# A change to a kernel

A Trainium2 kernel in raw Bass. Each change is traced through the code before it is run; then its result is given, and at the end why.

## The inputs

The reference program's inputs, by name, type and shape:

~~~text
x: float32 [6250, 128]
src: int32 [100000]
dst: int32 [100000]
L0_gnn_W: float32 [128, 128]
L0_gnn_att_src: float32 [8, 16]
L0_gnn_att_dst: float32 [8, 16]
L0_gnn_bias: float32 [128]
L0_gnn_bn_gamma: float32 [128]
L0_gnn_bn_beta: float32 [128]
L1_gnn_W: float32 [128, 128]
L1_gnn_b: float32 [128]
L1_gnn_gamma: float32 [128]
L1_gnn_beta: float32 [128]
L2_gnn_W_pre: float32 [256, 128]
L2_gnn_b_pre: float32 [128]
L2_gnn_W_post: float32 [1664, 128]
L2_gnn_b_post: float32 [128]
L2_gnn_W_lin: float32 [128, 128]
L2_gnn_b_lin: float32 [128]
L2_gnn_gamma: float32 [128]
L2_gnn_beta: float32 [128]
L3_gnn_W_l: float32 [128, 128]
L3_gnn_b_l: float32 [128]
L3_gnn_W_r: float32 [128, 128]
L3_gnn_b_r: float32 [128]
L3_gnn_att: float32 [128]
L3_gnn_bias: float32 [128]
~~~

## The kernel

This version passes the check below. Parts that the changes do not touch are left out, as marked.

~~~python
import concourse.bass as bass
from concourse import mybir
from contextlib import ExitStack
import math
F32, I32, BF16 = mybir.dt.float32, mybir.dt.int32, mybir.dt.bfloat16
ALU, ACT, AX = mybir.AluOpType, mybir.ActivationFunctionType, mybir.AxisListType
P = 128
D = 128
N = 6250
E = 100000
TILES = -(-N // P)
LAST = N - (TILES - 1) * P
CHUNKS = -(-E // P)
FULL = E // P
TAIL = E - FULL * P
GROUP = 8
GROUPS = -(-(CHUNKS + TILES - 1) // GROUP)
STEPS = GROUPS * GROUP
IT = -(-(STEPS + GROUP) // P)
SPAD = IT * P
SLOTS = GROUP * P
BIG = 1e38
HEADS, HF = 8, 16
# ... lines 24 to 31 left out
TG = 7
# ... lines 33 to 35 left out
    def sb(name, shape, dt):
        g[name] = ctx.enter_context(nc.sbuf_tensor(name, shape, dt))
# ... lines 38 to 41 left out
    sb("iota_col", [P, 1], F32)
    sb("ones", [P, P], F32)
    sb("mhalf", [P, P], F32)
    sb("loc", [P, SPAD], F32)
    sb("loc_end", [P, SPAD], F32)
# ... lines 47 to 66 left out
def wait(eng, sem, value):
    if isinstance(value, int) and value <= 0:
        return
    eng.wait_ge(sem, value)
def wait_alone(eng, sem, value, stood):
    if isinstance(value, int) and value <= 0:
        return
    eng.wait_ge(sem, value)
    if not isinstance(value, int):
        eng.sem_inc(stood, 1)
# ... lines 77 to 95 left out
def load_tiles(nc, engine, row, lo, n, top=TILES - 1):
# ... lines 97 to 102 left out
        self.nc, self.ctx, self.prefix, self.all = nc, ctx, prefix, []
# ... lines 104 to 114 left out
        def sb(name, shape, dt):
            return ctx.enter_context(nc.sbuf_tensor(name, shape, dt))
        sem = Semaphores(nc, ctx, "")
# ... lines 118 to 126 left out
        before = sb("before", [P, IT, SPAD], BF16)
# ... lines 128 to 249 left out
                def then(ins):
                    step(ins)
                    dve.wait_ge(v_done, n[0])
# ... lines 253 to 279 left out
                V.tensor_copy(g["iota_col"][:], intp[:, 0:1]).then_inc(consts, 1)
# ... lines 281 to 334 left out
                    V.tensor_scalar(g["loc_end"][:, cols], ps_t[:, 1, 0:P], -1.0, None, ALU.add)
# ... lines 336 to 376 left out
def norm_matmul(nc, g, name, H, W, NC, evacuate, loads=(), stores=(), column=None):
# ... lines 378 to 380 left out
    with ExitStack() as ctx:
        sem = Semaphores(nc, ctx, name)
        SQ = ctx.enter_context(nc.sbuf_tensor(name + "_sq", [P, 2, TG, D], F32))
# ... lines 384 to 406 left out
        with nc.Block() as block:
# ... lines 408 to 461 left out
            def _(dve):
# ... lines 463 to 465 left out
                for j in range(NG + 3):
# ... lines 467 to 472 left out
                    if 0 <= i < NG:
                        dve.wait_ge(squared, i + 1)
                        V.tensor_reduce(var[:, tiles(i)], SQ[:, i % 2], AX.X, ALU.add).then_inc(var_done, 1)
# ... lines 476 to 494 left out
def node_matmul(nc, g, name, SRC, W, NC, evacuate, loads=()):
    per = 512 // NC
    banks = [(u, min(per, TG - u)) for u in range(0, TG, per)]
    with ExitStack() as ctx:
        sem = Semaphores(nc, ctx, name)
# ... lines 500 to 505 left out
        stood = sem("_stood")
# ... lines 507 to 514 left out
        with nc.Block() as block:
# ... lines 516 to 520 left out
            def _(pool):
                def body(i):
                    wait_alone(pool, turned, i, stood)
                    pool.tensor_copy(STG[:], SRC[:, bass.ds(i * TG, TG), :]).then_inc(staged, 1)
                groups(pool, body)
            @block.tensor
            def _(pe):
                if loads:
                    pe.wait_ge(loaded, 16 * len(loads))
                def body(i):
# ... lines 531 to 534 left out
                    wait(pe, taken, i)
# ... lines 536 to 542 left out
            def _(act):
                def body(i):
                    wait_alone(act, turned, i + 1, stood)
                    nc.scalar.copy(HT[:, 0:4, :], TP[:, 0, :].rearrange("p (u n) -> p u n", n=P))
                    nc.scalar.copy(HT[:, 4:TG, :], TP[:, 1, 0:(TG - 4) * P].rearrange("p (u n) -> p u n", n=P)).then_inc(ht_in, 1)
                groups(act, body)
            @block.vector
            def _(dve):
                if loads:
                    dve.wait_ge(loaded, 16 * len(loads))
                def body(i):
                    wait(dve, taken, i)
# ... lines 555 to 562 left out
def batch_norm(nc, g, name, U, H, gamma, beta):
    with ExitStack() as ctx:
        sem = Semaphores(nc, ctx, name)
        SQ = ctx.enter_context(nc.sbuf_tensor(name + "_sq", [P, TILES, D], F32))
# ... lines 567 to 579 left out
        stood = sem("_stood")
        with nc.Block() as block:
# ... lines 582 to 594 left out
                        nc.tensor.matmul(out, g["ones"][:], A[:, bass.ds(t, 1), :].rearrange("p o d -> p (o d)"), start=start, stop=False)
# ... lines 596 to 608 left out
                    nc.tensor.matmul(out, g["ones"][0:LAST, :], A[0:LAST, TILES - 1, :],
                                     start=False, stop=True).then_inc(summed, 1)
# ... lines 611 to 613 left out
            def _(act):
                def square(i):
                    wait_alone(act, centred, i + 1, stood)
                    nc.scalar.activation(SQ[:, bass.ds(i * TG, TG), :], U[:, bass.ds(i * TG, TG), :], ACT.Square).then_inc(squared, 1)
# ... lines 618 to 620 left out
            def _(dve):
                V = nc.vector
                n = [0]
                def then(ins):
                    n[0] += 1
                    ins.then_inc(stat, 1)
                    dve.wait_ge(stat, n[0])
                dve.wait_ge(summed, 1)
                then(V.tensor_scalar(mean[:], PM[:, 0:D], 1.0 / N, None, ALU.mult))
                with dve.Fori(0, NG) as i:
                    group = U[:, bass.ds(i * TG, TG), :]
                    V.tensor_tensor(group, group, per_feature(mean[:], TG), ALU.subtract).then_inc(centred, 1)
# ... lines 633 to 646 left out
        self.eng, self.sem, self.n = eng, sem, before
    def then(self, ins):
        ins.then_inc(self.sem, 1)
        self.n = self.n + 1
        self.eng.wait_ge(self.sem, self.n)
def gather_step(g, pool, table, out, step, gathered):
    pool.indirect_dma_start(out=out, out_offset=None, in_=table,
                            in_offset=bass.IndirectOffsetOnAxis(ap=g["src_idx"][:, step:step + 1], axis=0)).then_inc(gathered, 16)
def onehot_rows(nodes, loc, k):
    return (nodes[:].unsqueeze(1).to_broadcast([P, GROUP, P]),
            loc[:, bass.ds(k * GROUP, GROUP)].unsqueeze(2).to_broadcast([P, GROUP, P]))
class SoftmaxParts:
    def __init__(self, nc, g, ctx, name, heads, ACC, scaled, onehot_type=F32):
        self.nc, self.g, self.heads, self.ACC = nc, g, heads, ACC
        self.scaled = scaled
        self.changes = GROUP + len(scaled)
        def sb(n, shape, dt=F32):
            return ctx.enter_context(nc.sbuf_tensor(name + n, shape, dt))
        self.sem = sem = Semaphores(nc, ctx, name)
        self.LR = sb("LR", [P, 2, SLOTS], BF16)
        self.MS = sb("MS", [heads, 2, SLOTS], BF16)
# ... lines 668 to 674 stand in the diff
        self.fac = sb("fac", [heads, 1])
        self.OH = sb("OH", [heads, P])
        self.LOC = sb("LOC", [P, 4, GROUP])
        self.DG = sb("DG", [heads, heads + 1])
        self.rest = sb("rest", [P, 1])
        self.R = sb("R", [P, heads])
        self.ET = ctx.enter_context(nc.psum_tensor(name + "ET", [heads, SLOTS], F32))
        self.SB = ctx.enter_context(nc.psum_tensor(name + "SB", [P, 512], F32))
        self.OUT = ctx.enter_context(nc.psum_tensor(name + "OUT", [P, 3, 512], F32))
        self.RP = self.SB[:, 256:256 + heads + 1]
        self.gathered = g["gathered"]
        self.base = g["rows_gathered"][:]
        self.locrow_in = [sem(f"locrow_in{b}") for b in range(2)]
        self.masks_in = [sem(f"masks_in{b}") for b in range(2)]
# ... lines 689 to 696 stand in the diff
        self.scores, self.scores_done = self.ET, self.et_done
        self.r_done = sem("r_done")
        self.p_done = sem("p_done")
        self.mm_done = sem("mm_done")
        self.acc_done = sem("acc_done")
        self.maxima_step = sem("maxima_step")
        self.factor_step = sem("factor_step")
        self.loc_in = sem("loc_in")
    def gathers(self, pool, table, G, rows, used, per=1):
        for k in range(GROUPS):
            b = k % 4
            wait(pool, used, per * (k - 3))
            for s in range(GROUP):
                gather_step(self.g, pool, table[:, :], G[:, b, s, 0:rows], k * GROUP + s, self.gathered[b])
    def rows_in(self, sp):
        def locrow(k, c):
            sp.dma_start(self.LR[:, c, :], self.g["row_loc"][bass.ds(k * SLOTS, SLOTS)].partition_broadcast(P)).then_inc(self.locrow_in[c], 16)
        def body(k, i, b):
            c = b % 2
            wait(sp, self.st_done, k - 1)
            locrow(k, c)
            wait(sp, self.drop_done, k - 1)
            for t, row in ((self.MS, "row_start"), (self.ME, "row_end")):
                sp.dma_start(t[:, c, :], self.g[row][bass.ds(k * SLOTS, SLOTS)].partition_broadcast(self.heads)).then_inc(self.masks_in[c], 16)
        in_groups_of_four(sp, body)
# ... lines 722 to 754 stand in the diff
        self.nc.scalar.copy(self.LOC[:, b, :], self.g["loc"][:, bass.ds(k * GROUP, GROUP)]).then_inc(self.loc_in, 1)
    def factor(self, act, k):
        wait_alone(act, self.drop_done, k + 1, self.stood)
        self.nc.scalar.activation(self.fac[:], self.drop[:], ACT.Exp).then_inc(self.fac_done, 1)
    def factor_diagonal(self, dve, k):
        dve.wait_ge(self.fac_done, k + 1)
        h = self.heads
# ... lines 762 to 765 left out
    def read_factors(self, dve, k):
        V, h = self.nc.vector, self.heads
# ... lines 768 to 781 left out
    def additions(self, dve, k, tiles, between):
        V, ACC, R, h = self.nc.vector, self.ACC, self.R, self.heads
# ... lines 784 to 795 left out
        AC = ACC.shape[2]
        for s, t in enumerate(tiles):
            dst = ACC[:, bass.ds(t, 1), :].rearrange("p o c -> p (o c)")
            dve.wait_ge(self.acc_done, done + len(self.scaled) + s)
            V.tensor_tensor(dst, dst, self.OUT[:, s // 3, (s % 3) * AC:(s % 3 + 1) * AC], ALU.add).then_inc(self.acc_done, 1)
            for work in between[s * len(between) // GROUP:(s + 1) * len(between) // GROUP]:
                work()
    def results_read(self, pe, k, last=GROUP - 1):
        wait(pe, self.acc_done, self.changes * k + 1 - (GROUP - 1 - last) if not is_first(k) else 0)
    def close(self, dve):
        dve.wait_ge(self.acc_done, self.changes * GROUPS + 1)
    def finish(self):
        self.sem.clear()
        for b in range(4):
            self.g["rows_gathered"][b] += 16 * GROUP * (GROUPS // 4)
def gat_pass(nc, g, table, destination, ACC):
    heads, hd, AC = HEADS, HF, ACC.shape[2]
    WC = D + heads
    with ExitStack() as ctx:
        def sb(n, shape, dt=F32):
            return ctx.enter_context(nc.sbuf_tensor("e0_" + n, shape, dt))
        parts = SoftmaxParts(nc, g, ctx, "e0_", heads, ACC, (slice(0, D), slice(D, WC)), BF16)
        sem = parts.sem
        G = sb("G", [P, 4, GROUP, WC])
        S = sb("S", [P, 2, GROUP, P])
        APART = sb("APART", [P, GROUP, P])
        Z = sb("Z", [P, GROUP, heads])
        exact = sb("exact", [P, TILES, heads])
        split = sb("split", [P, TILES, 3, heads], BF16)
# ... lines 825 to 831 stand in the diff
        dp_done = sem("dp_done")
# ... lines 833 to 839 stand in the diff
        rh_done = sem("rh_done")
        with nc.Block() as block:
            @block.gpsimd
            def _(pool):
                parts.gathers(pool, table, G, WC, rh_done, 4)
            @block.sync
            def _(sp):
                parts.rows_in(sp)
            @block.scalar
# ... lines 849 to 855 stand in the diff
                    wait_alone(act, s_done, k, parts.stood)
                    for s in range(GROUP):
                        ins = nc.scalar.activation(APART[:, s, :], g["iota_row"][:], ACT.Square,
                                                   bias=parts.LOC[:, b, s:s + 1], scale=-1.0)
                    ins.then_inc(apart_done, 1)
                    wait_alone(act, apart_done, k + 1, parts.stood)
                    wait_alone(act, parts.mm_done, k - 1, parts.stood)
                    nc.scalar.activation(S[:, b % 2], APART[:], ACT.Relu, bias=g["ones"][:, 0:1], scale=-1.0).then_inc(s_done, 1)
                def body(k, i, b):
# ... lines 865 to 871 stand in the diff
            def _(dve):
                V = nc.vector
                c = Count(dve, split_done, 0)
                c.then(V.tensor_copy(split[:, :, 0, :], destination))
                c.then(V.tensor_tensor(exact[:], destination, split[:, :, 0, :], ALU.subtract))
                c.then(V.tensor_copy(split[:, :, 1, :], exact[:]))
# ... lines 878 to 899 stand in the diff
                        dve.wait_ge(parts.gathered[b], parts.base[b] + 16 * GROUP * (i + 1))
                        dve.wait_ge(dp_done, k + 1)
                    else:
                        dve.wait_ge(summed, 3 * k + part)
                    V.tensor_tensor(Z[:], Z[:] if part else G[:, b, :, D:D + heads], dp_view[:, :, part, :],
                                    ALU.add).then_inc(summed, 1)
                def scores(k, b):
                    dve.wait_ge(summed, 3 * k + 3)
                    V.scalar_tensor_tensor(SC[:, b % 2], Z[:], SLOPE, Z[:], ALU.mult, ALU.max).then_inc(score, 1)
                def previous(k, b, between=()):
                    before = None if is_first(k) else k - 1
                    tiles = parts.tiles_of(dve, before)
                    differences(k, b)
                    parts.factor_diagonal(dve, k)
                    parts.accumulate(dve, before, tiles,
                                     [lambda part=part: weighted_rows(k, b, part) for part in range(4)] + list(between))
                    parts.read_factors(dve, k)
                def body(k, i, b):
                    between = []
                    if not is_last(k):
                        nxt = (k + 1, i + (b + 1) // 4, (b + 1) % 4)
                        between += [lambda part=part: score_sums(*nxt, part) for part in range(3)]
                        between.append(lambda: scores(k + 1, b + 1))
                    if is_first(k):
                        for work in between:
                            work()
                    else:
# ... lines 927 to 933 stand in the diff
                in_groups_of_four(dve, body)
                previous(GROUPS - 1, 3)
                parts.accumulate(dve, GROUPS - 1, parts.tiles_of(dve, GROUPS - 1))
                parts.close(dve)
            @block.tensor
            def _(pe):
                def destinations(k, b, tiles):
                    pe.wait_ge(parts.st_done, k + 1)
                    for s, t in enumerate(tiles):
                        ins = nc.tensor.matmul(dp_view[:, s], parts.ST[:, b % 2, s * P:(s + 1) * P],
                                               split[:, bass.ds(t, 1)].rearrange("p o c h -> p (o c h)"), start=True, stop=True)
                    ins.then_inc(dp_done, 1)
                def tiles_of(k):
                    return load_tiles(nc, mybir.EngineType.PE, g["tile_row"], k * GROUP, GROUP)
                def sums(k, b):
                    pe.wait_ge(s_done, k + 1)
                    for s in range(GROUP):
                        if s % 3 == 0:
                            last = min(s + 2, GROUP - 1)
                            pe.wait_ge(rh_done, 4 * k + last // 2 + 1)
                            parts.results_read(pe, k, last)
                        ins = nc.tensor.matmul(parts.OUT[:, s // 3, (s % 3) * AC:(s % 3 + 1) * AC], S[:, b % 2, s, :],
# ... lines 956 to 962 stand in the diff
                        tiles = tiles_of(k + 1)
                    pe.wait_ge(score, k + 1)
                    for s in range(GROUP):
                        ins = nc.tensor.transpose(parts.ET[:, s * P:(s + 1) * P], SC[:, b % 2, s, :], g["eye"][:])
                    ins.then_inc(parts.et_done, 1)
                    if not is_last(k):
                        destinations(k + 1, b + 1, tiles)
                    if not is_first(k):
                        parts.factor_of_nodes(pe, k - 1)
                        sums(k - 1, b + 3)
                    wait_alone(pe, parts.cm_done, k + 1, parts.stood)
                    for s in range(GROUP):
                        ins = nc.tensor.transpose(stab[:, s, :], parts.CM[:, s * P:(s + 1) * P], g["eye"][0:heads, 0:heads])
# ... lines 976 to 980 left out
def gatv2_pass(nc, g, table, minus_xr, ACC, att):
    AC = D + 1
    HALF = GROUP // 2
    with ExitStack() as ctx:
        def sb(n, shape, dt=F32):
            return ctx.enter_context(nc.sbuf_tensor("v_" + n, shape, dt))
        sem = Semaphores(nc, ctx, "v_")
        G = sb("G", [P, 4, GROUP, AC + 1])
        XR = sb("XR", [P, TILES, 3, D], BF16)
        LR = sb("LR", [P, 2, SLOTS], BF16)
        ST = sb("ST", [P, 2, SLOTS], BF16)
        MS = sb("MS", [GROUP, 2, P], BF16)
        ME = sb("ME", [GROUP, 2, P], BF16)
# ... lines 994 to 996 left out
        S = sb("S", [P, 2, GROUP, P])
        RH = sb("RH", [P, GROUP, AC])
        PW = sb("PW", [P, GROUP])
        R = sb("R", [P, 2, GROUP])
# ... lines 1001 to 1007 left out
        CM = sb("CM", [GROUP, P])
        DIF = sb("DIF", [GROUP, P])
        PR = sb("PR", [GROUP, P])
        drop = sb("drop", [GROUP, 1])
# ... lines 1012 to 1016 left out
        ROWS = ctx.enter_context(nc.psum_tensor("v_ROWS", [P, 512], F32))
        nodes, weights = NODES[:, 0:P], NX[:, 0:GROUP]
        scores, factors = ROWS[0:GROUP, 0:P], ROWS[:, P:P + GROUP]
        last_row, before = ROWS[0:1, 160:160 + GROUP], ROWS[0:GROUP, 192:193]
        gathered = g["gathered"]
        base = g["rows_gathered"][:]
        locrow_in = [sem(f"locrow_in{c}") for c in range(2)]
# ... lines 1024 to 1027 left out
        stood = sem("stood")
        st_done = sem("st_done")
# ... lines 1030 to 1040 left out
        cm_done = sem("cm_done")
# ... lines 1042 to 1057 left out
        with nc.Block() as block:
            @block.gpsimd
            def _(pool):
                pool.memset(G[:, :, :, 0:1], 1.0).then_inc(start, 1)
                for k in range(GROUPS):
                    b = k % 4
                    wait(pool, rh_done, GROUP * (k - 3))
# ... lines 1065 to 1067 left out
            def _(sp):
# ... lines 1069 to 1072 left out
                def body(k, i, b):
                    c = b % 2
                    wait(sp, st_done, k - 1)
                    sp.dma_start(LR[:, c, :], g["row_loc"][bass.ds(k * SLOTS, SLOTS)].partition_broadcast(P)).then_inc(locrow_in[c], 16)
                    wait(sp, drop_done, k - 1)
                    for t, row in ((MS, "row_start"), (ME, "row_end"), (MF, "row_first")):
                        sp.dma_start(t[:, c, :], g[row][bass.ds(k * SLOTS, SLOTS)].rearrange("(s e) -> s e", e=P)).then_inc(masks_in[c], 16)
                in_groups_of_four(sp, body)
            @block.scalar
            def _(act):
                for j in range(PARTS):
                    tiles = slice(j * per, (j + 1) * per)
                    nc.scalar.copy(XR[:, tiles, 0, :], minus_xr[:, tiles, :]).then_inc(split_step, 1)
                    act.wait_ge(acc_done, j + 1)
                    nc.scalar.copy(XR[:, tiles, 1, :], minus_xr[:, tiles, :]).then_inc(split_step, 1)
                def destinations(k, h):
                    wait_alone(act, nx_done, 2 * k + h + 1, stood)
                    wait_alone(act, lz_done, 2 * (k - 1) + h + 1, stood)
                    nc.scalar.copy(NXS[:, half(h)], NX[:]).then_inc(nxs_done, 1)
                def exponentials(k):
                    wait_alone(act, drop_done, k + 1, stood)
                    nc.scalar.activation(fac[:], drop[:], ACT.Exp).then_inc(fac_done, 1)
                    wait_alone(act, dif_done, k + 1, stood)
                    nc.scalar.activation(PR[:], DIF[:], ACT.Exp).then_inc(pr_done, 1)
                def weighted_rows(k, b):
                    wait_alone(act, weights_done, k + 1, stood)
                    nc.scalar.copy(PW[:], weights).then_inc(pw_done, 1)
                    wait_alone(act, pw_done, k + 1, stood)
                    for s in range(GROUP):
                        wait_alone(act, mm_done, GROUP * (k - 1) + s + 1, stood)
                        nc.scalar.activation(RH[:, s, :], G[:, b, s, 0:AC], ACT.Copy, scale=PW[:, s:s + 1]).then_inc(rh_done, 1)
# ... lines 1104 to 1113 left out
            def _(dve):
                V = nc.vector
                V.memset(state[:, 0:1], -BIG).then_inc(start, 1)
# ... lines 1117 to 1122 left out
                for j in range(PARTS):
                    tiles = slice(j * per, (j + 1) * per)
                    dve.wait_ge(split_step, 2 * j + 1)
                    V.tensor_tensor(minus_xr[:, tiles, :], minus_xr[:, tiles, :], XR[:, tiles, 0, :], ALU.subtract).then_inc(acc_done, 1)
# ... lines 1127 to 1129 left out
                V.memset(ACC[:], 0.0).then_inc(acc_done, 1)
                dve.wait_ge(whole_in, 32)
                V.tensor_scalar(others[:], first[:], g["iota_col"][:], None, ALU.not_equal).then_inc(start, 1)
                dve.wait_ge(start, 7)
                def node_slots(i, b):
                    c = b % 2
                    dve.wait_ge(locrow_in[c], 16 * (2 * i + b // 2 + 1))
                    V.tensor_scalar(ST[:, c, :], LR[:, c, :], g["iota_col"][:], None, ALU.is_equal).then_inc(st_done, 1)
                def node_slots_ahead(i, b):
                    node_slots(i + (b + 2) // 4, (b + 2) % 4)
# ... lines 1140 to 1152 left out
                def onehots(k, b):
                    wait(dve, mm_done, GROUP * (k - 1))
                    V.tensor_tensor(S[:, b % 2], *onehot_rows(nodes, g["loc"], k), ALU.is_equal).then_inc(s_done, 1)
                def over_steps(k, i, b):
# ... lines 1157 to 1163 left out
                    V.tensor_tensor_scan(out=state[:, lo + 1:lo + 1 + GROUP], data0=whole[:, bass.ds(k * GROUP, GROUP)], data1=last_row,
                                         initial=state[:, lo:lo + 1], op0=ALU.add, op1=ALU.max).then_inc(state_done, 1)
# ... lines 1166 to 1291 left out
def sum_pass(nc, g, table, ACC):
    name = "s_"
    AC = D + 1
    PER = 3
    with ExitStack() as ctx:
        sem = Semaphores(nc, ctx, name)
        G = ctx.enter_context(nc.sbuf_tensor(name + "G", [P, 2, GROUP, AC], F32))
        S = ctx.enter_context(nc.sbuf_tensor(name + "S", [P, 2, GROUP, P], F32))
# ... lines 1300 to 1303 left out
        stood = sem("p_stood")
# ... lines 1305 to 1309 left out
        with nc.Block() as block:
# ... lines 1311 to 1340 left out
            def _(pe):
                pe.wait_ge(start, 1)
                def body(k, i, b):
                    wait(pe, acc_done, 1 + GROUP * (k - 1) if not isinstance(k, int) or k >= 2 else 0)
# ... lines 1345 to 1354 left out
def moments_pass(nc, g, table, ACC):
    name = "m_"
    Q = 4
    with ExitStack() as ctx:
        def sb(n, shape, dt=F32):
            return ctx.enter_context(nc.sbuf_tensor(name + n, shape, dt))
        sem = Semaphores(nc, ctx, name)
        G = sb("G", [P, Q, GROUP, D])
        SQ = sb("SQ", [P, GROUP, D])
        S = sb("S", [P, 2, GROUP, P])
        SE = sb("SE", [P, 2, GROUP, P])
        MS = sb("MS", [P, 2, SLOTS], BF16)
        MN = sb("MN", [P, SLOTS], BF16)
        XT = sb("XT", [P, 2, 2, SLOTS])
# ... lines 1369 to 1375 left out
        stood = sem("p_stood")
# ... lines 1377 to 1381 left out
        sq_done = sem("sq_done")
# ... lines 1383 to 1386 left out
        with nc.Block() as block:
            @block.gpsimd
            def _(pool):
                for k in range(GROUPS):
                    wait(pool, step_done, (k - Q + 1) * GROUP)
# ... lines 1392 to 1394 left out
            def _(sp):
                def body(k, i, b):
                    wait(sp, scanned, 2 * (k - 1))
                    sp.dma_start(MS[:, b % 2, :], g["row_start"][bass.ds(k * SLOTS, SLOTS)].partition_broadcast(P)).then_inc(masks_in[b % 2], 16)
                in_groups_of_four(sp, body)
            @block.scalar
            def _(act):
                def minus_masks(k, i, b):
                    wait_alone(act, masks_in[b % 2], 16 * (2 * i + b // 2 + 1), stood)
                    wait_alone(act, scanned, 2 * k - 1, stood)
                    nc.scalar.activation(MN[:], MS[:, b % 2, :], ACT.Copy, scale=-1.0).then_inc(mn_done, 1)
                def back(k, i, b):
                    wait_alone(act, gathered[b], base[b] + 16 * GROUP * (i + 1), stood)
                    wait_alone(act, step_done, k * GROUP, stood)
                    nc.scalar.activation(SQ[:], G[:, b], ACT.Square).then_inc(sq_done, 1)
                    for q in range(4):
                        wait_alone(act, bk_done, 4 * k + q + 1, stood)
                        if q >= 2:
                            wait_alone(act, step_done, k * GROUP + 2 * (q - 1), stood)
                        nc.scalar.copy(XB[:, q % 2], BK[:, q % 2, :].rearrange("p (s m d) -> p s m d", s=2, m=2)).then_inc(xb_done, 1)
# ... lines 1415 to 1422 left out
            def _(dve):
# ... lines 1424 to 1442 left out
                V.memset(ACC[:], 0.0).then_inc(acc_done, 1)
                V.memset(XT[:, 1, 0, SLOTS - 1:SLOTS], BIG).then_inc(start, 1)
                V.memset(XT[:, 1, 1, SLOTS - 1:SLOTS], -BIG).then_inc(start, 1)
                dve.wait_ge(start, 2)
                def body(k, i, b):
# ... lines 1448 to 1453 left out
                    for m, (mask, op) in enumerate(((MN[:], ALU.min), (MS[:, c, :], ALU.max))):
                        wait(dve, scanned, 2 * k)
                        V.tensor_tensor_scan(out=XT[:, c, m, :], data0=mask, data1=GT[:],
                                             initial=XT[:, 1 - c, m, SLOTS - 1:SLOTS], op0=ALU.add, op1=op).then_inc(scanned, 1)
# ... lines 1458 to 1465 left out
                dve.wait_ge(acc_done, GROUP * GROUPS + 1)
            @block.tensor
            def _(pe):
                def turn(k, i, b):
                    wait(pe, scanned, 2 * k)
# ... lines 1471 to 1474 left out
                def turn_back(k, c, q):
                    wait(pe, xb_done, 4 * k + q - 1)
# ... lines 1477 to 1481 left out
                def sums(k, b):
# ... lines 1483 to 1486 left out
                    pe.wait_ge(sq_done, k + 1)
                    for s in range(GROUP):
                        bank = s % 4
                        pe.wait_ge(xb_done, 4 * k + s // 2 + 1)
                        wait(pe, acc_done, k * GROUP + s - 2)
                        nc.tensor.matmul(OUT[:, bank, 0:D], S[:, c, s, :], G[:, b, s, :], start=True, stop=True)
                        nc.tensor.matmul(OUT[:, bank, D:3 * D], SE[:, c, s, :], XB[:, (s // 2) % 2, s % 2].rearrange("p m d -> p (m d)"), start=True, stop=True)
                        nc.tensor.matmul(OUT[:, bank, 3 * D:4 * D], S[:, c, s, :], SQ[:, s, :], start=True, stop=True).then_inc(step_done, 1)
# ... lines 1495 to 1507 left out
def layer_gat(nc, g, w):
    with ExitStack() as ctx:
        sem = Semaphores(nc, ctx, "")
        H = ctx.enter_context(nc.sbuf_tensor("H0", [P, TILES, D], F32))
        XPA = ctx.enter_context(nc.sbuf_tensor("XPA", [P, TILES, D + 2 * HEADS], F32))
        with ExitStack() as c2:
            def sb(n, shape):
                return c2.enter_context(nc.sbuf_tensor("g0_" + n, shape, F32))
# ... lines 1516 to 1524 left out
            with nc.psum_tensor("g0_PW", [P, 2, 512], F32) as PW, nc.Block() as block:
# ... lines 1526 to 1531 left out
                def _(pe):
# ... lines 1533 to 1535 left out
                    nc.tensor.matmul(PW[:, 1, 0:2 * HEADS], WT[:], AB[:], start=True, stop=True).then_inc(turned, 1)
                @block.vector
                def _(dve):
# ... lines 1539 to 1542 left out
                    c.then(V.tensor_copy(WT[:], PW[:, 0, 0:D]))
                    c.then(V.tensor_scalar(first[:], g["iota_row"][:, 0:HEADS], -float(HF), g["iota_col"][:], ALU.mult, ALU.add))
                    c.then(V.tensor_scalar(mask[:], first[:], 0.0, None, ALU.is_ge))
                    c.then(V.scalar_tensor_tensor(mask[:], first[:], float(HF), mask[:], ALU.is_lt, ALU.mult))
                    V.tensor_scalar(AB[:, 0:HEADS], mask[:], att[:, 0:1], None, ALU.mult)
                    c.then(V.tensor_scalar(AB[:, HEADS:2 * HEADS], mask[:], att[:, 1:2], None, ALU.mult))
                    dve.wait_ge(turned, 2)
                    c.then(V.tensor_copy(W[:, D:D + 2 * HEADS], PW[:, 1, 0:2 * HEADS]))
# ... lines 1551 to 1557 stand in the diff
            def sb(n, shape):
                return c2.enter_context(nc.sbuf_tensor("f0_" + n, shape, F32))
            bias = sb("bias", [P, D])
            none = sb("none", [P, TILES])
            es = sb("es", [P, TILES, HEADS])
            mx = sb("mx", [P, TILES, HEADS])
            r = sb("r", [P, TILES, HEADS])
            loaded = sem("f0_loaded")
            chain = sem("f0_chain")
            exps = sem("f0_exps")
            with nc.Block() as block:
                @block.sync
                def _(sp):
                    sp.dma_start(bias[:], w["L0_gnn_bias"].partition_broadcast(P)).then_inc(loaded, 16)
                @block.scalar
                def _(act):
                    act.wait_ge(chain, 8)
                    nc.scalar.activation(r[:], r[:], ACT.Exp).then_inc(exps, 1)
                    nc.scalar.activation(es[:], es[:], ACT.Exp).then_inc(exps, 1)
                @block.vector
                def _(dve):
                    V = nc.vector
# ... lines 1580 to 1586 stand in the diff
                    c.then(V.tensor_tensor(es[:], es[:], mx[:], ALU.max))
                    c.then(V.tensor_tensor(mx[:], r[:], es[:], ALU.max))
                    c.then(V.tensor_tensor(r[:], r[:], mx[:], ALU.subtract))
                    c.then(V.tensor_tensor(es[:], es[:], mx[:], ALU.subtract))
                    dve.wait_ge(exps, 2)
                    c.then(V.tensor_tensor(mx[:], den, r[:], ALU.mult))
                    c.then(V.scalar_tensor_tensor(mx[:], mx[:], SOFTMAX_EPS, es[:], ALU.add, ALU.add))
# ... lines 1594 to 1596 left out
                    for h in range(HEADS):
                        cols = slice(h * HF, (h + 1) * HF)
                        wide = [P, TILES, HF]
                        V.tensor_tensor(U[:, :, cols], ACC[:, :, cols], r[:, :, h:h + 1].to_broadcast(wide), ALU.mult)
# ... lines 1601 to 1607 left out
def layer_gcn(nc, g, w):
    with ExitStack() as ctx:
        sem = Semaphores(nc, ctx, "")
# ... lines 1611 to 1618 left out
        ACC = ctx.enter_context(nc.sbuf_tensor("ACC1", [P, TILES, D + 1], F32))
# ... lines 1620 to 1622 left out
        bias = ctx.enter_context(nc.sbuf_tensor("b1", [P, D], F32))
# ... lines 1624 to 1644 left out
def layer_pna(nc, g, w):
    with ExitStack() as ctx:
        sem = Semaphores(nc, ctx, "")
# ... lines 1648 to 1655 left out
        ACC = ctx.enter_context(nc.sbuf_tensor("ACC2", [P, TILES, 4 * D], F32))
# ... lines 1657 to 1661 left out
        has = ctx.enter_context(nc.sbuf_tensor("has", [P, TILES], F32))
        with ExitStack() as c2:
# ... lines 1664 to 1666 left out
            bias = c2.enter_context(nc.sbuf_tensor("b2", [P, D], F32))
# ... lines 1668 to 1672 left out
            with nc.Block() as block:
# ... lines 1674 to 1677 left out
                def _(act):
                    act.wait_ge(chain, 1)
                    nc.scalar.activation(s2[:], rd[:], ACT.Ln, bias=g["ones"][:, 0:1]).then_inc(logs, 1)
                    act.wait_ge(chain, 4)
                    nc.scalar.activation(T[:], mean, ACT.Square).then_inc(logs, 1)
# ... lines 1683 to 1716 left out
def post_matmul(nc, g, w, ACC, H, s1, s2, U):
    PARTS = 13
    with ExitStack() as ctx:
        def sb(n, shape):
            return ctx.enter_context(nc.sbuf_tensor("p_" + n, shape, F32))
        sem = Semaphores(nc, ctx, "")
        WF = sb("WF", [P, PARTS, D])
        BIAS = sb("BIAS", [P, D])
        with ExitStack() as c2:
# ... lines 1726 to 1739 left out
            with nc.Block() as block:
                @block.sync
                def _(sp):
                    sp.dma_start(WP[:], w["L2_gnn_W_post"].rearrange("(k p) d -> p k d", p=P)).then_inc(loaded, 16)
                    sp.dma_start(WL[:], w["L2_gnn_W_lin"]).then_inc(loaded, 16)
                    sp.dma_start(bp[:], w["L2_gnn_b_post"].unsqueeze(1)).then_inc(loaded, 16)
                    sp.dma_start(bl[:], w["L2_gnn_b_lin"].partition_broadcast(P)).then_inc(loaded, 16)
                @block.tensor
                def _(pe):
                    pe.wait_ge(loaded, 64)
                    for k in range(PARTS + 1):
                        if k < PARTS:
                            wait(pe, turned_in, k - 1)
                            nc.tensor.transpose(PT[:, k % 2, 0:P], WP[:, k, :], g["eye"][:]).then_inc(turned, 1)
                        if k >= 1:
                            pe.wait_ge(turned_in, k)
                            wait(pe, fused_in, k - 2)
# ... lines 1757 to 1761 left out
                def _(act):
                    for k in range(PARTS):
                        act.wait_ge(turned, k + 1)
                        wait(act, fused, k - 1)
                        nc.scalar.copy(WPT[:, k % 2, :], PT[:, k % 2, 0:P]).then_inc(turned_in, 1)
                @block.vector
                def _(dve):
                    V = nc.vector
                    dve.wait_ge(loaded, 64)
                    V.tensor_scalar(bpr[:], g["ones"][:], bp[:], None, ALU.mult).then_inc(bias_rep, 1)
# ... lines 1772 to 1783 left out
        stood = sem("p_stood")
# ... lines 1785 to 1844 left out
def layer_gatv2(nc, g, w, out):
    with ExitStack() as ctx:
        sem = Semaphores(nc, ctx, "")
        XR = ctx.enter_context(nc.sbuf_tensor("XR3n", [P, TILES, D], F32))
        att = ctx.enter_context(nc.sbuf_tensor("att3", [D, 1], F32))
        bias = ctx.enter_context(nc.sbuf_tensor("bias3", [P, D], F32))
        with ExitStack() as c2:
# ... lines 1852 to 1861 left out
            with nc.psum_tensor("PW3", [P, 2, 512], F32) as PW, nc.Block() as block:
# ... lines 1863 to 1895 left out
        ACC = ctx.enter_context(nc.sbuf_tensor("ACC3", [P, TILES, D + 1], F32))
# ... lines 1897 to 1944 left out
~~~

## The check

Each version is built for the chip and then run in the instruction-level simulator with its race detector on. The run must end, and the outputs must be finite and agree with the reference within bounds. A version can fail by a data race, a semaphore race, a deadlock, NaN or inf, wrong values, a read of memory that it has not written, or a refusal by the build. The simulator fills memory that was never written with NaN and refuses most reads of bytes that still belong to an earlier tile.

## Change 1, to the kernel above

~~~diff
--- before.py
+++ after.py
@@ -668,7 +668,8 @@
         self.ME = sb("ME", [heads, 2, SLOTS], BF16)
         self.LF = sb("LF", [heads, 2])
         self.ST = sb("ST", [P, 2, SLOTS], onehot_type)
-        self.FW = sb("FW", [heads, 2, SLOTS])
+        self.last = sb("last", [heads, 2])
+        self.SQ = sb("SQ", [P, SLOTS], BF16)
         self.CM = sb("CM", [heads, SLOTS])
         self.cont = sb("cont", [heads, 1])
         self.drop = sb("drop", [heads, 1])
@@ -689,8 +690,11 @@
         self.start = sem("start")
         self.stood = sem("stood")
         self.st_done = sem("st_done")
+        self.lf_done = sem("lf_done")
+        self.sq_done = sem("sq_done")
         self.et_done = sem("et_done")
         self.cm_done = sem("cm_done")
+        self.cm_step = sem("cm_step")
         self.drop_done = sem("drop_done")
         self.fac_done = sem("fac_done")
         self.dg_done = sem("dg_done")
@@ -722,33 +726,42 @@
     def prepare(self, dve):
         V = self.nc.vector
         V.memset(self.ACC[:], 0.0).then_inc(self.acc_done, 1)
-        V.memset(self.FW[:, 1, SLOTS - 1:SLOTS], -BIG).then_inc(self.start, 1)
+        V.memset(self.last[:, 1:2], -BIG).then_inc(self.start, 1)
         V.memset(self.DG[:, self.heads:self.heads + 1], 1.0 / self.heads).then_inc(self.start, 1)
-        self.node_slots(dve, 0, 0)
-        self.node_slots(dve, 0, 1)
+        self.first_slots(dve, 0, 0)
+        self.first_slots(dve, 0, 1)
         dve.wait_ge(self.start, 2)
-    def node_slots(self, dve, i, b):
+    def first_slots(self, dve, i, b):
         V, c = self.nc.vector, b % 2
         dve.wait_ge(self.locrow_in[c], 16 * (2 * i + b // 2 + 1))
-        V.tensor_copy(self.LF[:, c:c + 1], self.LR[0:self.heads, c, 0:1])
-        V.tensor_scalar(self.ST[:, c, :], self.LR[:, c, :], self.g["iota_col"][:], None, ALU.is_equal).then_inc(self.st_done, 1)
-    def node_slots_ahead(self, dve, i, b):
-        self.node_slots(dve, i + (b + 2) // 4, (b + 2) % 4)
+        V.tensor_copy(self.LF[:, c:c + 1], self.LR[0:self.heads, c, 0:1]).then_inc(self.lf_done, 1)
+    def first_slots_ahead(self, dve, i, b):
+        self.first_slots(dve, i + (b + 2) // 4, (b + 2) % 4)
+    def node_slots(self, act, k, i, b, read):
+        c = b % 2
+        wait_alone(act, self.locrow_in[c], 16 * (2 * i + b // 2 + 1), self.stood)
+        if not isinstance(k, int) or k > 0:
+            wait_alone(act, self.st_done, k, self.stood)
+        self.nc.scalar.activation(self.SQ[:], self.LR[:, c, :], ACT.Square, bias=self.g["iota_col"][:], scale=-1.0).then_inc(self.sq_done, 1)
+        wait_alone(act, self.sq_done, k + 1, self.stood)
+        wait_alone(act, read, k - 1, self.stood)
+        self.nc.scalar.activation(self.ST[:, c, :], self.SQ[:], ACT.Relu, bias=self.g["ones"][:, 0:1], scale=-1.0).then_inc(self.st_done, 1)
     def running_maxima(self, dve, k, i, b):
         V, p = self.nc.vector, b % 2
-        FW, CM, drop = self.FW, self.CM, self.drop
+        last, CM, drop = self.last, self.CM, self.drop
         dve.wait_ge(self.masks_in[p], 32 * (2 * i + b // 2 + 1))
         dve.wait_ge(self.scores_done, k + 1)
-        V.tensor_tensor_scan(out=FW[:, p, :], data0=self.MS[:, p, :], data1=self.scores[:],
-                             initial=FW[:, 1 - p, SLOTS - 1:SLOTS], op0=ALU.add, op1=ALU.max).then_inc(self.maxima_step, 1)
-        dve.wait_ge(self.st_done, k + 1)
+        V.tensor_tensor_scan(out=self.ET[:], data0=self.MS[:, p, :], data1=self.ET[:],
+                             initial=last[:, 1 - p:2 - p], op0=ALU.add, op1=ALU.max).then_inc(self.maxima_step, 1)
+        dve.wait_ge(self.lf_done, k + 1)
         V.tensor_scalar(self.OH[:], self.g["iota_row"][0:self.heads, :], self.LF[:, p:p + 1], None, ALU.is_equal)
         V.tensor_scalar(self.cont[:], self.MS[:, p, 0:1], -0.5, None, ALU.is_ge).then_inc(self.maxima_step, 1)
         dve.wait_ge(self.maxima_step, 3 * k + 2)
-        V.tensor_tensor_scan(out=CM[:, ::-1], data0=self.ME[:, p, ::-1], data1=FW[:, p, ::-1],
-                             initial=-BIG, op0=ALU.add, op1=ALU.max).then_inc(self.cm_done, 1)
-        dve.wait_ge(self.cm_done, k + 1)
-        V.tensor_tensor(drop[:], FW[:, 1 - p, SLOTS - 1:SLOTS], CM[:, 0:1], ALU.subtract).then_inc(self.maxima_step, 1)
+        V.tensor_tensor_scan(out=CM[:, ::-1], data0=self.ME[:, p, ::-1], data1=self.ET[:, ::-1],
+                             initial=-BIG, op0=ALU.add, op1=ALU.max).then_inc(self.cm_step, 1)
+        V.tensor_copy(last[:, p:p + 1], self.ET[:, SLOTS - 1:SLOTS]).then_inc(self.cm_done, 1)
+        dve.wait_ge(self.cm_step, k + 1)
+        V.tensor_tensor(drop[:], last[:, 1 - p:2 - p], CM[:, 0:1], ALU.subtract).then_inc(self.maxima_step, 1)
         dve.wait_ge(self.maxima_step, 3 * k + 3)
         V.tensor_tensor(drop[:], drop[:], self.cont[:], ALU.mult).then_inc(self.drop_done, 1)
     def edge_nodes(self, k, b):
@@ -825,7 +838,10 @@
         SC = sb("SC", [P, 2, GROUP, heads])
         DIF = sb("DIF", [P, GROUP, heads])
         RH = sb("RH", [P, 2, GROUP, AC])
+        has = sb("has", [P, SPAD])
         DP = ctx.enter_context(nc.psum_tensor("e0_DP", [P, 512], F32))
+        PP = ctx.enter_context(nc.psum_tensor("e0_PP", [P, 512], F32))
+        weight = PP[:, 0:GROUP * heads].rearrange("p (s h) -> p s h", h=heads)
         dp_view = DP[:, 0:GROUP * 3 * heads].rearrange("p (s c h) -> p s c h", c=3, h=heads)
         stab = parts.SB[:, 0:GROUP * heads].rearrange("p (s h) -> p s h", h=heads)
         split_done = sem("split_done")
@@ -833,7 +849,7 @@
         apart_done = sem("apart_done")
         summed = sem("summed")
         score = sem("score")
-        has_done = sem("has_done")
+        exp_done = sem("exp_done")
         s_done = sem("s_done")
         stab_done = sem("stab_done")
         dif_done = sem("dif_done")
@@ -849,7 +865,9 @@
             def _(act):
                 def weights(k, b):
                     wait_alone(act, dif_done, k + 1, parts.stood)
-                    nc.scalar.activation(RH[:, b % 2, :, D:D + heads], DIF[:], ACT.Exp).then_inc(parts.p_done, 1)
+                    nc.scalar.activation(RH[:, b % 2, :, D:D + heads], DIF[:], ACT.Exp).then_inc(exp_done, 1)
+                    wait_alone(act, exp_done, k + 1, parts.stood)
+                    nc.scalar.copy(weight, RH[:, b % 2, :, D:D + heads]).then_inc(parts.p_done, 1)
                 def onehots(k, b):
                     parts.edge_nodes(k, b)
                     wait_alone(act, parts.loc_in, k + 1, parts.stood)
@@ -865,7 +883,11 @@
                     if not is_first(k):
                         weights(k - 1, b + 3)
                     onehots(k, b)
+                    if not (isinstance(k, int) and k >= GROUPS - 2):
+                        parts.node_slots(act, k + 2, i + (b + 2) // 4, (b + 2) % 4, dp_done)
                     parts.factor(act, k)
+                parts.node_slots(act, 0, 0, 0, dp_done)
+                parts.node_slots(act, 1, 0, 1, dp_done)
                 in_groups_of_four(act, body)
                 weights(GROUPS - 1, 3)
             @block.vector
@@ -878,22 +900,20 @@
                 c.then(V.tensor_tensor(exact[:], exact[:], split[:, :, 1, :], ALU.subtract))
                 c.then(V.tensor_copy(split[:, :, 2, :], exact[:]))
                 parts.prepare(dve)
+                c.then(V.tensor_scalar(has[:], g["loc_end"][:], 0.0, None, ALU.is_ge))
                 def differences(k, b):
                     p = b % 2
                     dve.wait_ge(stab_done, k + 1)
                     V.tensor_tensor(DIF[:], SC[:, p], stab, ALU.subtract).then_inc(dif_done, 1)
-                    V.tensor_scalar(RH[:, p, :, AC - 1:AC], g["loc_end"][:, bass.ds(k * GROUP, GROUP)].unsqueeze(2),
-                                    0.0, None, ALU.is_ge).then_inc(has_done, 1)
-                    dve.wait_ge(has_done, k + 1)
                     V.tensor_tensor(RH[:, p, :, WC:WC + heads], stab,
-                                    RH[:, p, :, AC - 1:AC].to_broadcast([P, GROUP, heads]), ALU.mult)
+                                    has[:, bass.ds(k * GROUP, GROUP)].unsqueeze(2).to_broadcast([P, GROUP, heads]), ALU.mult)
                 def weighted_rows(k, b, part):
                     if part == 0:
                         dve.wait_ge(parts.p_done, k + 1)
                     steps = slice(part * GROUP // 4, (part + 1) * GROUP // 4)
                     V.tensor_tensor(RH[:, b % 2, steps, 0:D].rearrange("p s (h f) -> p s h f", h=heads),
                                     G[:, b, steps, 0:D].rearrange("p s (h f) -> p s h f", h=heads),
-                                    RH[:, b % 2, steps, D:D + heads].unsqueeze(3).to_broadcast([P, GROUP // 4, heads, hd]),
+                                    weight[:, steps, :].unsqueeze(3).to_broadcast([P, GROUP // 4, heads, hd]),
                                     ALU.mult).then_inc(rh_done, 1)
                 def score_sums(k, i, b, part):
                     if part == 0:
@@ -927,7 +947,7 @@
                         previous(k - 1, (b + 3) % 4, between)
                     parts.running_maxima(dve, k, i, b)
                     if not (isinstance(k, int) and k >= GROUPS - 2):
-                        parts.node_slots_ahead(dve, i, b)
+                        parts.first_slots_ahead(dve, i, b)
                 for part in range(3):
                     score_sums(0, 0, 0, part)
                 scores(0, 0)
@@ -956,7 +976,7 @@
                                                RH[:, b % 2, s, :], start=True, stop=True)
                     ins.then_inc(parts.mm_done, 1)
                 tiles = tiles_of(0)
-                pe.wait_ge(split_done, 5)
+                pe.wait_ge(split_done, 6)
                 destinations(0, 0, tiles)
                 def body(k, i, b):
                     if not is_last(k):
@@ -1551,7 +1571,7 @@
             norm_matmul(nc, g, "nm0", H, W[:], D + 2 * HEADS,
                         lambda i, t, m, ps, k: nc.vector.tensor_copy(XPA[:, t:t + m, :], ps),
                         stores=((g["tab0"], XPA[:, :, 0:D + HEADS], True),))
-        ACC = ctx.enter_context(nc.sbuf_tensor("ACC0", [P, TILES, D + 2 * HEADS + 1], F32))
+        ACC = ctx.enter_context(nc.sbuf_tensor("ACC0", [P, TILES, D + 2 * HEADS], F32))
         gat_pass(nc, g, g["tab0"], XPA[:, :, D + HEADS:D + 2 * HEADS], ACC)
         U = ctx.enter_context(nc.sbuf_tensor("U0", [P, TILES, D], F32))
         with ExitStack() as c2:
@@ -1580,7 +1600,7 @@
                     c = Count(dve, chain, 0)
                     th = [P, TILES, HEADS]
                     den, big = ACC[:, :, D:D + HEADS], ACC[:, :, D + HEADS:D + 2 * HEADS]
-                    c.then(V.tensor_scalar(none[:], ACC[:, :, D + 2 * HEADS], -1.0, BIG, ALU.add, ALU.mult))
+                    c.then(V.tensor_scalar(none[:], ACC[:, :, D], 0.5, -BIG, ALU.is_lt, ALU.mult))
                     c.then(V.tensor_tensor(r[:], big, none[:].unsqueeze(2).to_broadcast(th), ALU.add))
                     c.then(V.tensor_tensor(es[:], XPA[:, :, D:D + HEADS], XPA[:, :, D + HEADS:], ALU.add))
                     c.then(V.tensor_scalar(mx[:], es[:], SLOPE, None, ALU.mult))
~~~

### Trace

**Step 1. The hunks.**
- Buffers: `FW` goes; `last` [8,2] F32 and `SQ` [128,1024] BF16 come.
- Semaphores `lf_done`, `sq_done` and `cm_step` come.
- `prepare`/`node_slots`: DVE keeps only the `LF` copy (`first_slots`). ACT now builds `ST` with Square and Relu and increments `st_done`.
- `running_maxima`: the scan runs in place in PSUM `ET`; `last` carries the final column; `cm_done` moves to the copy into `last`.
- `gat_pass`: new `has` [128,SPAD] and PSUM `PP`, whose view is `weight`; `has_done` goes and `exp_done` comes.
- ACT `weights` copies the exponentials into `PP`. ACT `body` and its preamble call `node_slots`.
- DVE `c.then` writes `has`; `differences` reads it, `weighted_rows` reads `weight`. DVE calls `first_slots_ahead`; PE waits `split_done` 6.
- `ACC0` loses a column; `none` comes from the denominator.

**Step 2. Space and shapes.** CHUNKS = 782, GROUPS = 104, STEPS = 832, IT = 7, SPAD = 896. SBUF per partition gains 2048 + 3584 + 8 bytes. It loses 8192 for `FW`, 196 for `ACC` and 64 for `RH`, so it shrinks. PSUM: `ET` 2 banks, `SB` 1, `OUT` 3, `DP` 1, `PP` 1, which is exactly 8. AC is now 144; columns 0:128, 128:136 and 136:144 of `RH` are all written, and 3·144 = 432 fits a 512-word bank.

**Step 3. In-place scan.** The scan has `MS` in SBUF and `ET` in PSUM, so one PSUM input, and it writes fp32. The reverse scan also has one PSUM input. Could PE overwrite `ET` too early? PE body k ends with `wait_alone(pe, parts.cm_done, k + 1, ...)` before the next transposes. `cm_done` comes from the `last` copy, which follows the reverse scan on VectorE, a strict FIFO per the Trainium skill, where the next op starts only after the pipe empties. This covers both the reads of `ET` and the write of `CM`.

**Step 4. `last`.** At k=0, p=0, the initial is `last[:, 1:2]`, set by the memset, with `dve.wait_ge(self.start, 2)`. At k=1 it is `last[:, 0:1]`, copied at k=0 ahead of `drop`, whose `maxima_step` 3 is waited on. The copy at k=1 writes column 1, last read by `drop` at k=0, which has finished. `maxima_step` still rises by 3 per step: scan, `cont`, `drop`.

**Step 5. `PP` and `has`.** ACT waits `exp_done` k+1 before its copy into `weight`; DVE part 0 waits `p_done` k+1. The overwrite for k+1 follows `dif_done` k+2, which DVE issues after `weighted_rows(k)`. `has` is the sixth `c.then` and DVE waits on it itself; PE's constant 6 agrees with the five earlier steps plus this one.

**Step 6. `ST` on ACT.** Square gives (iota − loc)², then Relu(1 − that): 1 on equality and 0 for any other integer, and BF16 rounding keeps 0 and 1 exact. The values in `row_loc` are filled in lines left out. `SQ` reuse waits `st_done` k. `ST[c]` for k replaces k−2 and waits `dp_done` ≥ k−1, which is the count after `destinations(k-2)`. No cycle shows: `destinations(k+1)` in PE body k needs `node_slots(k+1)` from ACT body k−1, which needs only `dp_done` k.

**Step 7. Who still reads `LR`, and what guards it?** `rows_in` has `wait(sp, self.st_done, k - 1)` before `locrow(k, c)`. Formerly DVE copied `LF` from `LR`, then made `ST` and incremented `st_done`, so the count covered both reads. Now `st_done` covers only ACT's reads. The DVE copy increments `lf_done`, and no printed line of the sync engine waits on that.

**Step 8. Does another wait cover it later?** Take `locrow(6)`, replacing chunk 4 in `LR[:, 0]`. Sync body 5 has already waited `drop_done` ≥ 4, so the drop of chunk 3 has finished. DVE copied `LF` for chunk 4 at the end of body 2, before `running_maxima(3)`. It is therefore ordered. The same holds for `locrow(3)`: body 2 waits `drop_done` ≥ 1, which follows all of `prepare`. The last trips follow the same middle-trip count.

**Step 9. The first reuse.** For `locrow(2)`, the preceding bodies' drop waits are −1 (k=0) and 0 (k=1); `wait` returns on an integer of that size, and a wait for 0 would hold nothing anyway. Body 2 waits only `st_done` ≥ 1 before its DMA into `LR[:, 0, :]`. The first `st_done` comes from `parts.node_slots(act, 0, 0, 0, dp_done)`. That call waits `locrow_in[0]` ≥ 16 and `sq_done` ≥ 1; `st_done` is skipped for k=0 and `dp_done` has value −1. Nothing in it depends on DVE.

**Step 10. Where is DVE then?** Before `first_slots(0, 0)`, DVE runs five chained split operations and `V.memset(self.ACC[:], 0.0)`, 49·144 = 7056 elements per partition at one element per cycle, about 7.3 µs. ACT needs the first row DMA (256 KiB, around 3 µs) and two 1024-element activations of about 1.1 µs each. So `st_done` 1 may well arrive before DVE reads `LR[0:8, 0, 0:1]`. The DMA of chunk 2 then writes those bytes with no ordering against that read. `LF` for chunk 0 could hold chunk 2's first node.

**Step 11. Remaining place: `none`.** The denominator's maximum element contributes exp(0) = 1 and later factors keep it, so a node with edges has about 1 or more, and one without has 0; a threshold of 0.5 separates them.

**Step 12. Weighing.** Space, PSUM handover and counts close. The open fault is `locrow(2)` against the `LF` copy of chunk 0: the removed DVE increment of `st_done` carried that order, and the drop wait is empty for the first two bodies. The pair is unordered whatever the timing, and the timing makes the overlap likely. The forecast is a data race on `LR`; wrong values would only follow from it.

Verdict before the run: it fails with a data race (chance of passing: 7 in 100).

### Result

The version failed with a data race.

~~~text
RaceCondition: Single-core race (core 0)
WRITE(e0_LR) without proper synchronization with prior op READ(e0_LR) which is DVE instruction #232, but this WRITE is only synchronized with DVE instructions through #223. The current op is SDMA packets on HWDGE queue of SP (qSPDynamicHW) engines 0,1,2,3,4,5,6,7,8,9,10,11,12,13,14,15 (#36 on engine 0).
Prior Instruction I-4884 : DVE TensorCopy wait:S[e0_locrow_in0]>=16 out=[dt.float32@e0_LF_set:[[2, 8], [1, 1]]] in=[dt.bfloat16@e0_LR_set:[[2048, 8], [1, 1]]]  update:S[e0_lf_done]++1
Current Instruction I-4373 :  SP DMACopy wait:S[e0_st_done]>=1 out=[dt.bfloat16@e0_LR_set:[[2048, 128], [1, 1024]]] in=[dt.bfloat16@dr_row_loc_set+2048:[[0, 128], [1, 1024]]] queue=qSPDynamicHW mode=Copy oob_is_err=True cce_op=AluOpType.bypass single_packet=False ant_dge_precooked=True  update:S[e0_locrow_in0]+=16
~~~

## Trying a fix

Step 9 found this: the SP DMACopy waits only e0_st_done>=1 and is ordered through DVE #223, short of DVE #232, the e0_LF copy that increments e0_lf_done. Sync must wait for lf_done at k - 1 as well, before each locrow; ACT's reads stay under st_done.

~~~diff
--- before.py
+++ after.py
@@ -719,4 +719,5 @@
             c = b % 2
             wait(sp, self.st_done, k - 1)
+            wait(sp, self.lf_done, k - 1)
             locrow(k, c)
             wait(sp, self.drop_done, k - 1)
~~~

lf_done reaches k - 1 with the LF copy of chunk k - 2, the previous user of that half of LR. For k = 2 that is DVE #232 itself. That copy is issued in prepare or in DVE body k - 4 and needs only its own row DMA, so no cycle arises. No space or semaphore is added. A fault in the moved ST or in the in-place scan could still be hidden, but their counts close on recounting. Chance of passing: 86 in 100.

The patched version passed the check.

The run confirms that the added wait ends the race and that no second fault shows in the simulator; the patched version was not run on a chip. It is a cure. It gives up `locrow(2)` landing before DVE has split and cleared.

"before each locrow" asks too much: from `locrow(3)` on the drop waits already order the copy. "needs only its own row DMA" omits the earlier DVE work. Waiting `lf_done` in ACT's `node_slots`, before the Relu that increments `st_done`, is another place (not run).

## Why change 1 failed

Before the change one increment, on the later of two DVE reads of `LR` in one queue, covered both for the sync engine. The rule comes from the message and agrees with the Trainium skill's page "Trainium Architecture — The Big Picture": engines run in parallel and synchronize only through semaphores. On a chip, when the DMA lands first, `LF` would take chunk 2's node (not run).

The trace in hindsight. Steps 7 to 10 decided it, and steps 9 and 10 together name the exact pair: the write in step 9, the read in step 10.

Step 3 is false in "the next op starts only after the pipe empties": the Trainium skill's page "VectorE: DVE Perf Modes" says an op that is not held starts earlier, and that DRAIN is no data-visibility fence.

Step 6 is false in "needs only `dp_done` k": `node_slots(k+1)` also waits `locrow_in`, `st_done` k+1 and `sq_done` k+2, behind ACT's earlier work.

Step 11 rests on the accumulation lines left out, and step 6 on unseen `row_loc` values. The patched version passed in the simulator with the code of steps 3 to 6 and 11 unchanged, so there those doubts close; for a chip step 3's stays open.

To carry over. When one of two reads of a DMA-filled buffer moves to another engine together with the semaphore increment that covered both, check that the refill is still ordered after the read left behind, by its own wait or through another, above all in the first trips, where later waits are still empty.
